# Merging the high and low activation parts into one tile and folding their two products with the high weights into matmuls whose PSUM output pattern repeats

A Trainium2 kernel in raw Bass, reviewed for correctness before it was run.

## The reference

~~~python
import numpy as np
import jax
import jax.numpy as jnp
def _softmax(x, axis=-1):
    return jax.nn.softmax(x, axis=axis)
def _gelu(x):
    return jax.nn.gelu(x, approximate=True)
def _silu(x):
    return jax.nn.silu(x)
def _sigmoid(x):
    return jax.nn.sigmoid(x)
def _layernorm(x, axis=-1, eps=1e-05):
    m = jnp.mean(x, axis=axis, keepdims=True)
    v = jnp.var(x, axis=axis, keepdims=True)
    return (x - m) / jnp.sqrt(v + eps)
def _scatter_add(tgt, idx, src, axis=0):
    return tgt.at[idx].add(src)
def _segment_sum(src, seg, n):
    return jax.ops.segment_sum(src, seg, n)
kernel_name = 'mk_rec_standalone_d1_rec_r8_7edb0b'
def setup_inputs(seed: int=0):
    np.random.seed(seed)
    _w = jnp.asarray
    def _rec_inputs():
        import jax
        import jax.numpy as jnp
        _rk = jax.random.key(seed)
        r_x = -0.000520686 + 1.00062 * jax.random.normal(jax.random.fold_in(_rk, 1), (512, 2, 1024), jnp.float32)
        return r_x
    r_x = _rec_inputs()
    def _L0_rec_setup():
        import jax, jax.numpy as jnp
        import numpy as np
        B, L, D, F = (1024, 2, 1024, 4096)
        key = jax.random.key(seed)
        k1, k2, k3 = jax.random.split(key, 3)
        scale = 1.0 / np.sqrt(D)
        x = jax.random.normal(k1, (B, L, D), dtype=jnp.float32)
        W_enc = jax.random.normal(k2, (L, D, F), dtype=jnp.float32) * scale
        b_enc = jnp.zeros((F,), dtype=jnp.float32)
        W_dec = jax.random.normal(k3, (L, F, D), dtype=jnp.float32) * scale
        b_dec = jnp.zeros((L, D), dtype=jnp.float32)
        return {'x': x, 'W_enc': W_enc, 'b_enc': b_enc, 'W_dec': W_dec, 'b_dec': b_dec}
    _L0_rec_all = _L0_rec_setup()
    _L0_rec_in = {k: v for k, v in _L0_rec_all.items() if k in ('W_enc', 'b_enc', 'W_dec', 'b_dec')}
    del _L0_rec_all
    return {'r_x': r_x, 'L0_rec_W_enc': _L0_rec_in['W_enc'], 'L0_rec_b_enc': _L0_rec_in['b_enc'], 'L0_rec_W_dec': _L0_rec_in['W_dec'], 'L0_rec_b_dec': _L0_rec_in['b_dec']}
def reference(r_x, L0_rec_W_enc, L0_rec_b_enc, L0_rec_W_dec, L0_rec_b_dec):
    import jax
    import jax.numpy as jnp
    def _L0_rec_ref(x, W_enc, b_enc, W_dec, b_dec):
        import jax, jax.numpy as jnp
        import numpy as np
        B, L, D, F = (1024, 2, 1024, 4096)
        f = jax.nn.relu(jnp.einsum('bld,ldf->bf', x, W_enc) + b_enc)
        x_hat = jnp.einsum('bf,lfd->bld', f, W_dec) + b_dec
        return x_hat
    y = _L0_rec_ref(r_x, L0_rec_W_enc, L0_rec_b_enc, L0_rec_W_dec, L0_rec_b_dec)
    return y
_drawn_inputs = setup_inputs
def setup_inputs(seed=0):
    import zlib
    import numpy as np
    out = dict(_drawn_inputs(seed))
    spreads = {'L0_rec_b_enc': (0.0, 0.1), 'L0_rec_b_dec': (0.0, 0.1)}
    factors = {}
    for name, (base, spread) in spreads.items():
        noise = np.random.default_rng([zlib.crc32(name.encode()), seed]).standard_normal(out[name].shape)
        drawn = base * np.exp(spread * noise) if base else spread * noise
        out[name] = jnp.asarray(drawn.astype(out[name].dtype))
    for name, factor in factors.items():
        out[name] = (out[name] * factor).astype(out[name].dtype)
    return out
~~~

## The kernel before

This version passed the check below.

~~~python
from contextlib import ExitStack
import concourse.bass as bass
from concourse import mybir
def autoencoder_kernel(nc, xT, w_enc, b_enc, w_dec, b_dec, outT):
    F32 = mybir.dt.float32
    F32R = mybir.dt.float32r
    ACT = mybir.ActivationFunctionType
    ALU = mybir.AluOpType
    P = 128
    K, B = xT.shape
    LAYERS, F, D = w_dec.shape
    BANKS = 8
    W = BANKS * P
    ENC_K, DEC_K = K // P, F // P
    ENC_PASSES, DEC_PASSES = F // W, LAYERS * D // W
    assert D == W and B == 512
    ENC_CHUNKS = ENC_PASSES * ENC_K
    SPLIT = 4
    RAW = 8
    AHEAD = SPLIT - 1
    assert ENC_K % RAW == 0 and DEC_K % RAW == 0 and RAW % SPLIT == 0
    PIECES = 4
    PIECE = W // PIECES
    WARM = 8
    ENC_ROUNDS, DEC_ROUNDS = ENC_K // RAW, DEC_K // RAW
    DEC_FIRST = ENC_PASSES * ENC_ROUNDS
    w_enc = w_enc.rearrange("l d f -> (l d) f")
    with ExitStack() as ctx:
        def sbuf(name, shape, dt=F32):
            return ctx.enter_context(nc.sbuf_tensor(name, shape, dt))
        def sem(name):
            return ctx.enter_context(nc.semaphore(name))
        x_sb = sbuf("x_sb", [P, ENC_K, B])
        f_sb = sbuf("f_sb", [P, DEC_K, B])
        w_raw = sbuf("w_raw", [P, RAW, W])
        w_hi = sbuf("w_hi", [P, SPLIT, W], F32R)
        w_lo = sbuf("w_lo", [P, SPLIT, W], F32R)
        v_hi = sbuf("v_hi", [P, SPLIT, B], F32R)
        v_lo = sbuf("v_lo", [P, SPLIT, B], F32R)
        out_sb = sbuf("out_sb", [P, BANKS, B])
        zeros = sbuf("zeros", [P, B], mybir.dt.bfloat16)
        b_enc_sb = sbuf("b_enc_sb", [P, DEC_K])
        b_dec_sb = sbuf("b_dec_sb", [P, DEC_PASSES * BANKS])
        sums = ctx.enter_context(nc.psum_tensor("sums", [P, BANKS, B], F32))
        w_loaded = [sem(f"w_loaded{s}") for s in range(RAW)]
        x_loaded = [sem(f"x_loaded{j}") for j in range(ENC_K)]
        bias_loaded = sem("bias_loaded")
        piece_loaded = [sem(f"piece_loaded{q}") for q in range(PIECES - 1)]
        hi_begun = sem("hi_begun")
        lo_begun = sem("lo_begun")
        zeros_set = sem("zeros_set")
        hi_done = sem("hi_done")
        lo_done = sem("lo_done")
        tile_multiplied = sem("tile_multiplied")
        bank_drained = sem("bank_drained")
        stored = [sem(f"stored{m}") for m in range(BANKS)]
        block = ctx.enter_context(nc.Block())
        @block.sync
        def _(sp):
            def load_w(src, rounds, j):
                if type(rounds) is not int or rounds * RAW + j >= RAW:
                    sp.wait_ge(lo_done, rounds * RAW + (j - RAW + 1))
                sp.dma_start(w_raw[:, j % RAW, :], src).then_inc(w_loaded[j % RAW], 16)
            def store(h):
                for m in range(BANKS):
                    sp.wait_ge(bank_drained, (ENC_PASSES + h) * BANKS + m + 1)
                    row = (h * BANKS + m) * P
                    sp.dma_start(outT[row:row + P, :], out_sb[:, m, :]).then_inc(stored[m], 16)
            for j in range(ENC_K):
                sp.dma_start(x_sb[:, j, :], xT[j * P:(j + 1) * P, :]).then_inc(x_loaded[j], 16)
                if j > 0:
                    load_w(w_enc[j * P:(j + 1) * P, 0:W], 0, j)
                else:
                    for q in range(PIECES):
                        cols = slice(q * PIECE, (q + 1) * PIECE)
                        sp.dma_start(w_raw[:, 0, cols], w_enc[0:P, cols]).then_inc(
                            piece_loaded[q] if q < PIECES - 1 else w_loaded[0], 16)
            sp.dma_start(b_enc_sb[:], b_enc).then_inc(bias_loaded, 16)
            sp.dma_start(b_dec_sb[:], b_dec).then_inc(bias_loaded, 16)
            with sp.Fori(1, ENC_PASSES) as g:
                for j in range(ENC_K):
                    load_w(w_enc[j * P:(j + 1) * P, bass.ds(g * W, W)], g * ENC_ROUNDS, j)
            for h in range(DEC_PASSES):
                first = DEC_FIRST + h * DEC_ROUNDS
                for j in range(RAW):
                    load_w(w_dec[h, j * P:(j + 1) * P, :], first, j)
                if h > 0:
                    store(h - 1)
                with sp.Fori(1, DEC_ROUNDS) as r:
                    for j in range(RAW):
                        load_w(w_dec[h, bass.ds(r * (RAW * P) + j * P, P), :], r + first, j)
            store(DEC_PASSES - 1)
            for m in range(BANKS):
                sp.wait_ge(stored[m], DEC_PASSES * 16)
        @block.scalar
        def _(act):
            def hi(v, rounds, j):
                act.wait_ge(w_loaded[j % RAW], (rounds + (j // RAW + 1)) * 16)
                if type(rounds) is not int or rounds * RAW + j >= SPLIT:
                    act.wait_ge(tile_multiplied, rounds * (RAW * BANKS) + (j + 1 - SPLIT) * BANKS)
                nc.scalar.copy(v_hi[:, j % SPLIT, :], v)
                nc.scalar.copy(w_hi[:, j % SPLIT, :], w_raw[:, j % RAW, :]).then_inc(hi_done, 1)
            def hi_x(rounds, j):
                act.wait_ge(x_loaded[j], 16)
                hi(x_sb[:, j, :], rounds, j)
            def drain_encoder(g, rounds):
                act.wait_ge(bias_loaded, 32)
                for m in range(BANKS):
                    act.wait_ge(tile_multiplied, rounds * (RAW * BANKS) + (m + 1 - BANKS))
                    tile = g * BANKS + m
                    nc.scalar.activation(f_sb[:, bass.ds(tile, 1), :], sums[:, m:m + 1, :], ACT.Relu,
                                         bias=b_enc_sb[:, bass.ds(tile, 1)]).then_inc(bank_drained, 1)
            def drain_decoder(h):
                rounds = DEC_FIRST + (h + 1) * DEC_ROUNDS
                for m in range(BANKS):
                    act.wait_ge(tile_multiplied, rounds * (RAW * BANKS) + (m + 1 - BANKS))
                    if h > 0:
                        act.wait_ge(stored[m], h * 16)
                    tile = h * BANKS + m
                    nc.scalar.activation(out_sb[:, m, :], sums[:, m, :], ACT.Identity,
                                         bias=b_dec_sb[:, tile:tile + 1]).then_inc(bank_drained, 1)
            act.wait_ge(x_loaded[0], 16)
            nc.scalar.copy(v_hi[:, 0, :], x_sb[:, 0, :]).then_inc(hi_begun, 1)
            for q in range(PIECES):
                cols = slice(q * PIECE, (q + 1) * PIECE)
                act.wait_ge(piece_loaded[q] if q < PIECES - 1 else w_loaded[0], 16)
                nc.scalar.copy(w_hi[:, 0, cols], w_raw[:, 0, cols]).then_inc(
                    hi_begun if q < PIECES - 1 else hi_done, 1)
            for j in range(1, SPLIT):
                hi_x(0, j)
            with act.Fori(0, ENC_PASSES - 1) as g:
                for j in range(SPLIT, ENC_K):
                    hi_x(g * ENC_ROUNDS, j)
                for j in range(AHEAD):
                    hi_x((g + 1) * ENC_ROUNDS, j)
                drain_encoder(g, (g + 1) * ENC_ROUNDS)
                hi_x((g + 1) * ENC_ROUNDS, AHEAD)
            for j in range(SPLIT, ENC_K):
                hi_x((ENC_PASSES - 1) * ENC_ROUNDS, j)
            act.wait_ge(bank_drained, (ENC_PASSES - 1) * BANKS)
            for j in range(AHEAD):
                hi(f_sb[:, j, :], DEC_FIRST, j)
            drain_encoder(ENC_PASSES - 1, DEC_FIRST)
            act.wait_ge(bank_drained, ENC_PASSES * BANKS)
            for h in range(DEC_PASSES):
                first = DEC_FIRST + h * DEC_ROUNDS
                for j in range(AHEAD, RAW):
                    hi(f_sb[:, j, :], first, j)
                with act.Fori(1, DEC_ROUNDS) as r:
                    for j in range(RAW):
                        hi(f_sb[:, bass.ds(r * RAW + j, 1), :], r + first, j)
                if h + 1 < DEC_PASSES:
                    for j in range(AHEAD):
                        hi(f_sb[:, j, :], first + DEC_ROUNDS, j)
                drain_decoder(h)
        @block.vector
        def _(dve):
            def lo(v, rounds, j):
                dve.wait_ge(hi_done, rounds * RAW + (j + 1))
                nc.vector.tensor_tensor(v_lo[:, j % SPLIT, :], v, v_hi[:, j % SPLIT, :].bitcast(F32),
                                        ALU.subtract)
                nc.vector.tensor_tensor(w_lo[:, j % SPLIT, :], w_raw[:, j % RAW, :],
                                        w_hi[:, j % SPLIT, :].bitcast(F32),
                                        ALU.subtract).then_inc(lo_done, 1)
            nc.vector.memset(zeros[:], 0.0).then_inc(zeros_set, 1)
            dve.wait_ge(hi_begun, 1)
            nc.vector.tensor_tensor(v_lo[:, 0, :], x_sb[:, 0, :], v_hi[:, 0, :].bitcast(F32),
                                    ALU.subtract).then_inc(lo_begun, 1)
            for q in range(PIECES):
                cols = slice(q * PIECE, (q + 1) * PIECE)
                if q < PIECES - 1:
                    dve.wait_ge(hi_begun, q + 2)
                else:
                    dve.wait_ge(hi_done, 1)
                nc.vector.tensor_tensor(w_lo[:, 0, cols], w_raw[:, 0, cols], w_hi[:, 0, cols].bitcast(F32),
                                        ALU.subtract).then_inc(lo_begun if q < PIECES - 1 else lo_done, 1)
            for j in range(1, ENC_K):
                lo(x_sb[:, j, :], 0, j)
            with dve.Fori(1, ENC_PASSES) as g:
                for j in range(ENC_K):
                    lo(x_sb[:, j, :], g * ENC_ROUNDS, j)
            for h in range(DEC_PASSES):
                first = DEC_FIRST + h * DEC_ROUNDS
                with dve.Fori(0, DEC_ROUNDS) as r:
                    for j in range(RAW):
                        lo(f_sb[:, bass.ds(r * RAW + j, 1), :], r + first, j)
        @block.tensor
        def _(pe):
            def multiply(rounds, j, start=False, stop=False, drained=None):
                pe.wait_ge(hi_done, rounds * RAW + (j + 1))
                pe.wait_ge(lo_done, rounds * RAW + (j + 1))
                s = j % SPLIT
                for m in range(BANKS):
                    if drained is not None:
                        pe.wait_ge(bank_drained, drained + (m + 1))
                    cols = slice(m * P, (m + 1) * P)
                    out = sums[:, m, :]
                    nc.tensor.matmul(out, w_hi[:, s, cols], v_hi[:, s, :], start=start, stop=False)
                    nc.tensor.matmul(out, w_hi[:, s, cols], v_lo[:, s, :], start=False, stop=False)
                    nc.tensor.matmul(out, w_lo[:, s, cols], v_hi[:, s, :], start=False,
                                     stop=stop).then_inc(tile_multiplied, 1)
            pe.wait_ge(zeros_set, 1)
            for _ in range(WARM):
                nc.tensor.matmul(sums[:, BANKS - 1, :], zeros[:, 0:P], zeros[:], start=True, stop=True)
            for m in range(BANKS):
                q = m * P // PIECE
                if q < PIECES - 1:
                    pe.wait_ge(hi_begun, q + 2)
                else:
                    pe.wait_ge(hi_done, 1)
                cols = slice(m * P, (m + 1) * P)
                out = sums[:, m, :]
                nc.tensor.matmul(out, w_hi[:, 0, cols], v_hi[:, 0, :], start=True, stop=False)
                if m == 0:
                    pe.wait_ge(lo_begun, 1)
                nc.tensor.matmul(out, w_hi[:, 0, cols], v_lo[:, 0, :], start=False, stop=False)
                if q < PIECES - 1:
                    pe.wait_ge(lo_begun, q + 2)
                else:
                    pe.wait_ge(lo_done, 1)
                nc.tensor.matmul(out, w_lo[:, 0, cols], v_hi[:, 0, :], start=False,
                                 stop=False).then_inc(tile_multiplied, 1)
            with pe.Fori(0, ENC_PASSES) as g:
                for j in range(1, ENC_K):
                    multiply(g * ENC_ROUNDS, j, stop=j == ENC_K - 1)
                multiply((g + 1) * ENC_ROUNDS, 0, start=True, drained=g * BANKS)
            for h in range(DEC_PASSES):
                first = DEC_FIRST + h * DEC_ROUNDS
                if h > 0:
                    multiply(first, 0, start=True, drained=(ENC_PASSES + h - 1) * BANKS)
                for j in range(1, RAW):
                    multiply(first, j)
                with pe.Fori(1, DEC_ROUNDS - 1) as r:
                    for j in range(RAW):
                        multiply(r + first, j)
                for j in range(RAW):
                    multiply(first + DEC_ROUNDS - 1, j, stop=j == RAW - 1)
def kernel(r_x, L0_rec_W_enc, L0_rec_b_enc, L0_rec_W_dec, L0_rec_b_dec):
    import numpy as np
    import concourse.bacc as bacc
    from concourse.bass_utils import run_bass_kernel_spmd
    x, w_enc, b_enc, w_dec, b_dec = (np.asarray(a) for a in (
        r_x, L0_rec_W_enc, L0_rec_b_enc, L0_rec_W_dec, L0_rec_b_dec))
    batch, layers, width = x.shape
    arrays = {
        "xT": np.ascontiguousarray(x.reshape(batch, layers * width).T),
        "w_enc": np.ascontiguousarray(w_enc),
        "b_enc": np.ascontiguousarray(b_enc.reshape(-1, 128).T),
        "w_dec": np.ascontiguousarray(w_dec),
        "b_dec": np.ascontiguousarray(b_dec.reshape(-1, 128).T),
    }
    nc = bacc.Bacc("TRN2", target_bir_lowering=False, num_devices=1)
    args = [nc.dram_tensor(name, a.shape, mybir.dt.from_np(a.dtype), kind="ExternalInput").ap()
            for name, a in arrays.items()]
    out = nc.dram_tensor("outT", (layers * width, batch), mybir.dt.float32, kind="ExternalOutput").ap()
    autoencoder_kernel(nc, *args, out)
    result = run_bass_kernel_spmd(nc, [arrays], core_ids=[0])
    outT = result.results[0]["outT"]
    return np.ascontiguousarray(outT.T).reshape(batch, layers, width)
~~~

## The change

The kernel emulates fp32 products with three float32r matmuls per weight tile: hi×hi, hi×lo and lo×hi. This version stores the high and low parts of the activations side by side in `v_hl`, so that one moving operand can carry both. Each matmul against `w_hi` streams 256 batch columns of the high part and then the same 256 of the low part. Its output is a 256-column half of a PSUM bank, broadcast over the pair, so the two products are to be summed in place by PSUM accumulation.

~~~diff
--- before.py
+++ after.py
@@ -34,10 +34,11 @@
         f_sb = sbuf("f_sb", [P, DEC_K, B])
         w_raw = sbuf("w_raw", [P, RAW, W])
         w_hi = sbuf("w_hi", [P, SPLIT, W], F32R)
         w_lo = sbuf("w_lo", [P, SPLIT, W], F32R)
-        v_hi = sbuf("v_hi", [P, SPLIT, B], F32R)
-        v_lo = sbuf("v_lo", [P, SPLIT, B], F32R)
+        v_hl = sbuf("v_hl", [P, SPLIT, 2, B], F32R)
+        v_hi = v_hl[:, :, 0, :]
+        v_lo = v_hl[:, :, 1, :]
         out_sb = sbuf("out_sb", [P, BANKS, B])
         zeros = sbuf("zeros", [P, B], mybir.dt.bfloat16)
         b_enc_sb = sbuf("b_enc_sb", [P, DEC_K])
         b_dec_sb = sbuf("b_dec_sb", [P, DEC_PASSES * BANKS])
@@ -194,10 +195,11 @@
                     if drained is not None:
                         pe.wait_ge(bank_drained, drained + (m + 1))
                     cols = slice(m * P, (m + 1) * P)
                     out = sums[:, m, :]
-                    nc.tensor.matmul(out, w_hi[:, s, cols], v_hi[:, s, :], start=start, stop=False)
-                    nc.tensor.matmul(out, w_hi[:, s, cols], v_lo[:, s, :], start=False, stop=False)
+                    for q in range(2):
+                        bs = slice(q * 256, q * 256 + 256)
+                        nc.tensor.matmul(sums[:, m, bs].unsqueeze(1).to_broadcast((P, 2, 256)), w_hi[:, s, cols], v_hl[:, s, :, bs], start=start and q == 0, stop=False)
                     nc.tensor.matmul(out, w_lo[:, s, cols], v_hi[:, s, :], start=False,
                                      stop=stop).then_inc(tile_multiplied, 1)
             pe.wait_ge(zeros_set, 1)
             for _ in range(WARM):
@@ -209,12 +211,13 @@
                 else:
                     pe.wait_ge(hi_done, 1)
                 cols = slice(m * P, (m + 1) * P)
                 out = sums[:, m, :]
-                nc.tensor.matmul(out, w_hi[:, 0, cols], v_hi[:, 0, :], start=True, stop=False)
                 if m == 0:
                     pe.wait_ge(lo_begun, 1)
-                nc.tensor.matmul(out, w_hi[:, 0, cols], v_lo[:, 0, :], start=False, stop=False)
+                for qq in range(2):
+                    bs = slice(qq * 256, qq * 256 + 256)
+                    nc.tensor.matmul(sums[:, m, bs].unsqueeze(1).to_broadcast((P, 2, 256)), w_hi[:, 0, cols], v_hl[:, 0, :, bs], start=qq == 0, stop=False)
                 if q < PIECES - 1:
                     pe.wait_ge(lo_begun, q + 2)
                 else:
                     pe.wait_ge(lo_done, 1)
~~~

## The check

The check is the build for the chip, then a run in the instruction-level simulator with its race detector on. The run must end, and the outputs must be finite and agree with the reference within bounds. The ways it can end:

A. it passes
B. a data race: two accesses to the same memory (SBUF, PSUM or DRAM) that nothing orders, a PSUM bank conflict among them
C. a semaphore race: a wait that different increments can meet, or an increment or clear that is not ordered with a wait and can change what the wait sees
D. deadlock or hang: instructions wait on each other for ever, whether the build finds the cycle, the simulator stops, or the run times out
E. NaN or inf turns up in an output or on the way
F. wrong values: finite, but they differ from the reference by more than the check allows
G. a read of memory that was never written or still holds another tile's data, or an access out of bounds
H. the build refuses the kernel: no space, an operand or instruction that the hardware rules do not allow, or a check of the builder such as low-precision accumulation
I. the chip stops the program with an error

## The review, before the run

**Output pattern (least trusted).** The new output is `sums[:, m, bs].unsqueeze(1).to_broadcast((P, 2, 256))`. It is a [128, 2, 256] pattern with step 0 in the middle dimension. One instruction produces 512 columns but names only 256 PSUM words, each twice. Columns 0..255 carry w_hi·v_hi and columns 256..511 carry w_hi·v_lo. The result is right only if the second visit to a word adds to what the first visit of the same instruction wrote.

*Matmul with start.* For chunk 0 of each pass, q == 0 runs with `start=True`. The Trainium skill's PSUM page describes `first_mm` as clearing the zero region's bits and then overwriting the elements of the destination pattern. Read literally, both visits overwrite. Columns 0..255 of every bank then keep only w_hi·v_lo and lose w_hi·v_hi for that chunk. In the encoder that is 128 of 2048 contraction terms. The preactivation has a standard deviation of about 1.41 and the lost part about 0.35, far beyond rounding error.

*Matmuls without start.* If the machine evaluates bits and old data for the whole pattern and then stores, the second copy gets old + lo and wins. The dominant hi·hi product is then lost on every chunk that goes through `multiply`. If it goes word by word, the bit set by the first visit makes the second visit add, and these matmuls are right. The q == 1 half of a starting chunk has the same dependence: its bits are clear, so the first visit overwrites and the second must add.

Passing therefore needs two things: sequential visits, and a `start` that only clears bits once. No line of the kernel secures either. The old code had two separate instructions and needed neither.

**Bank-wide clear.** `start=start and q == 0` is sound as far as it goes. The clear covers the whole 2 KiB bank, so the second half needs no clear of its own, and a second clear would wipe the bits of the first half. The warm-up matmuls on bank 7 are cleared by its own starting matmul.

**Builder.** The shapes agree: output [128, 2, 256], moving [128, 2, 256], stationary [128, 128]. There are 512 columns per matmul within one bank. A check against repeated output elements could refuse the pattern, but none is visible.

**Ordering of v_hl.** ACT writes the hi half and DVE writes the lo half, on disjoint bytes. PE reads both after `pe.wait_ge(hi_done, ...)` and `pe.wait_ge(lo_done, ...)`. Slot reuse still waits on `tile_multiplied` at `(j + 1 - SPLIT) * BANKS`. DVE writes v_lo only after the `hi_done` that follows that wait. Safe.

**First chunk.** `pe.wait_ge(lo_begun, 1)` now precedes the first matmul, which reads v_lo. `lo_begun` 1 is the v_lo subtraction. Later banks follow in PE order. ACT and DVE do not need PE for chunk 0, so there is no cycle. `qq` avoids clobbering `q`, which the later `lo_begun` wait uses.

**Counts.** `tile_multiplied` still rises once per bank per chunk, on the third matmul. `hi_begun` and `lo_begun` still reach 4. `hi_done` and `lo_done` are untouched.

**PSUM hand-over.** `bank_drained` is waited on before the first new matmul of each bank. The encoder and decoder drains still wait for the last chunk's third matmul. Safe.

**Space and views.** `v_hl` takes 4·2·512·4 = 16 KiB per partition, the same as the two old tiles. `v_hi` and `v_lo` are strided views, and `.bitcast(F32)` keeps the element size. No unwritten bytes are read.

**Numerics otherwise.** The lo×hi product and the biases are unchanged. Nothing creates NaN.

Chances: A 0.27, B 0.03, C 0.01, D 0.01, E 0.01, F 0.48, G 0.01, H 0.17, I 0.01.

Forecast: F

## The result

The version was refused by the build.

~~~text
AssertionError: Matmult output 0 (sums): the access pattern [[4096, 128], [0, 2], [1, 256]] ([step, count] pairs, steps in elements) names some elements more than once. No semaphore wait can go between two writes of one instruction, and bass does not define which of them stays (an accumulating DMA loses additions). Name each element once, or split the instruction into several, each waiting for the one before to complete.
  line 259, in kernel: autoencoder_kernel(nc, *args, out)
  line 188, in autoencoder_kernel: @block.tensor
  line 219, in _: nc.tensor.matmul(sums[:, m, bs].unsqueeze(1).to_broadcast((P, 2, 256)), w_hi[:, 0, cols], v_hl[:, 0, :, bs], start=qq == 0, stop=False)
~~~

## Why

The fault is the output operand that the change gives to both rewritten matmuls: `sums[:, m, bs].unsqueeze(1).to_broadcast((P, 2, 256))`.

`sums` is [128, 8, 512], so one partition row is 8 × 512 = 4096 elements. The slice `sums[:, m, bs]` is [128, 256] with steps 4096 and 1. `unsqueeze(1)` followed by `to_broadcast` inserts a dimension of count 2 whose step is 0. That gives the pattern in the message: `[[4096, 128], [0, 2], [1, 256]]`. It stands for 512 writes per partition onto 256 words, each word named twice.

The moving operand `v_hl[:, s, :, bs]` has the matching shape [128, 2, 256]. It reads 256 high columns and then 256 low columns, all distinct. A repeat on the reading side would be a different matter; the refusal concerns the written operand only.

The builder rejects an instruction whose output names an element twice, because no semaphore wait can stand between two writes of one instruction and bass does not define which write stays. The kernel needs the second write to add to the first, which is one particular answer to that undefined question.

The trace points at line 219, the first-chunk matmul with `start=qq == 0`. The tensor block emits that loop before any call to `multiply`. Its first trip, `m == 0` and `qq == 0`, is therefore the first instruction with this pattern to be built. The matmul inside `multiply` has the same output expression and was not reached.

No repair is shown. A small one, not run, keeps the `v_hl` tile and its two views and puts the earlier pair back at both sites. In `multiply`:

`nc.tensor.matmul(out, w_hi[:, s, cols], v_hi[:, s, :], start=start, stop=False)`
`nc.tensor.matmul(out, w_hi[:, s, cols], v_lo[:, s, :], start=False, stop=False)`

The first-chunk loop takes the same pair with slot 0 and `start=True`. Each instruction then names 512 distinct words, and the sum is formed between instructions. This removes the cause rather than silencing the check. The version before the change passed with these same matmuls, reading separate `v_hi` and `v_lo` tiles, and in `multiply` no wait stands between them. The Trainium skill's PSUM page says matmuls start and complete in program order, so the second accumulates onto the first.

Nothing in the matmul count is lost. The change issues two matmuls of 2 × 256 = 512 columns per bank, and the old form issues two of 512. Both stream 1024 columns against `w_hi`.

Several changed parts play no part in the refusal. These are the allocation of `v_hl`, the views `v_hi` and `v_lo`, the earlier position of `pe.wait_ge(lo_begun, 1)`, and the rule that only the first half carries `start`. Since the build stopped, no run shows whether the strided views or the moved wait pass the race detector.

The evidence does not settle what a matmul with such an output would compute, in the simulator or on a chip.

## On a chip

Not settled by anything shown. The Trainium skill's PSUM page defines overwrite and accumulate through the has_written bits, but does not describe one matmul whose output names a word twice. The message says that no semaphore wait can go between the two writes and that bass does not define which of them stays, so wrong sums are possible but not shown.

## The review in hindsight

The review named the cause and chose another letter. It put the output pattern first, described it correctly as "a [128, 2, 256] pattern with step 0 in the middle dimension", and noted that 256 words are each named twice. It also saw that success hung on behaviour of which it said "No line of the kernel secures either."

The step that went wrong is in its builder paragraph: "A check against repeated output elements could refuse the pattern, but none is visible." It took the absence of a visible check as grounds to let the instruction build, and put 0.48 on wrong values against 0.17 on refusal. That weighting leaned, unchecked, on the builder emitting an operand for which the review itself could find no defined meaning.

The pattern could be written out from the code alone: row step 4096, then [0, 2], then [1, 256]. A zero step with a count above 1 in a destination can be recognised when the kernel is built, before any arithmetic is simulated. The skill's DMA page already gives the parallel rule for DMA destinations, to name each element once. The code above does not contain the builder's check, so certainty was not available, but refusal deserved more weight than a numerical outcome that only arises after the build.

Its closures on ordering, counts and space are consistent with the evidence, though the build stopped before any run could test them.

## What to carry to other kernels

When a change merges several accumulating instructions into one, write out the output's [step, count] pairs and look for a step of 0 with a count above 1. Such a broadcast belongs on a source. On a matmul output this builder refuses it, because no semaphore wait can go between two writes of one instruction and bass does not define which of them stays. Keep accumulation between separate matmuls, and count columns before and after to see whether the merge saves anything.
